# A change to a kernel

A Trainium2 kernel in raw Bass. Each change is traced through the code before it is run; then its result is given, and at the end why.

## The inputs

From the reference program:

~~~python
kernel_name = 'mk_xattn_seq_d4_seqx_r8_2d69d7'
~~~

The reference program's inputs, by name, type and shape:

~~~text
x: float32 [4, 512, 128]
ctx_1024: float32 [4, 154, 128]
itok_BxS2_4_31999: int32 [4, 154]
ctxb_2048x64: float32 [4, 154, 64]
L0_xattn_A: float32 [64, 64]
L0_xattn_Bmat: float32 [128, 64]
L0_xattn_Cmat: float32 [64, 128]
L0_xattn_W_in: float32 [128, 128]
L0_xattn_b_in: float32 [128]
L0_xattn_W_qkv: float32 [384, 128]
L0_xattn_b_qkv: float32 [384]
L0_xattn_W_o: float32 [128, 128]
L0_xattn_b_o: float32 [128]
L0_xattn_W_prog: float32 [128, 64]
L0_xattn_b_prog: float32 [128]
L0_xattn_g1: float32 [128]
L0_xattn_beta1: float32 [128]
L0_xattn_g2: float32 [128]
L0_xattn_beta2: float32 [128]
L1_xattn_W_qkv: float32 [384, 128]
L1_xattn_b_qkv: float32 [384]
L1_xattn_W_o: float32 [128, 128]
L1_xattn_b_o: float32 [128]
L1_xattn_ln_gamma: float32 [128]
L1_xattn_ln_beta: float32 [128]
L2_xattn_ln1_g: float32 [128]
L2_xattn_ln1_b: float32 [128]
L2_xattn_w_qkv: float32 [384, 128]
L2_xattn_w_prj1: float32 [128, 128]
L2_xattn_b_prj1: float32 [128]
L2_xattn_ln2_g: float32 [128]
L2_xattn_ln2_b: float32 [128]
L2_xattn_w_q: float32 [128, 128]
L2_xattn_w_kv: float32 [256, 128]
L2_xattn_w_prj2: float32 [128, 128]
L2_xattn_b_prj2: float32 [128]
L2_xattn_ln3_g: float32 [128]
L2_xattn_ln3_b: float32 [128]
L2_xattn_w_fc1: float32 [512, 128]
L2_xattn_b_fc1: float32 [512]
L2_xattn_w_fc2: float32 [128, 512]
L2_xattn_b_fc2: float32 [128]
L3_xattn_ln_g: float32 [128]
L3_xattn_ln_b: float32 [128]
L3_xattn_wq: float32 [128, 1024]
L3_xattn_bq: float32 [1024]
L3_xattn_wkv: float32 [128, 2048]
L3_xattn_bkv: float32 [2048]
L3_xattn_wo: float32 [1024, 128]
L3_xattn_bo: float32 [128]
~~~

## The kernel

This version passes the check below. Parts that the changes do not touch are left out, as marked.

~~~python
from contextlib import ExitStack
import numpy as np
import concourse.bass as bass
from concourse import mybir
F32 = mybir.dt.float32
BF16 = mybir.dt.bfloat16
ACT = mybir.ActivationFunctionType
ALU = mybir.AluOpType
AXX = mybir.AxisListType.X
B, T, D = 4, 512, 128
KV, KP = 154, 160
KL = KV - 128
C = 128
NCH = T // C
TOK = B * C
S = 64
HID = 512
EPS = 1e-5
HS3 = 64
# ... lines 20 to 22 left out
KPART = (0, 1, 2, 0, 1, 0)
NCOMBO = len(QPART)
class Layer:
    def __init__(self, name, heads, hd, own_keys=False, causal=False):
        self.name, self.heads, self.hd = name, heads, hd
        self.own_keys, self.causal = own_keys, causal
        self.packs = heads // 4
        self.wide = hd == HS3
        self.per_tile = 1 if hd == 16 else 2
    def leftover(self, c):
        return not self.own_keys and not (self.causal and c == 0)
    def units(self, c):
        out = [("left", 0, 0)] if self.leftover(c) else []
        blocks = range(c + 1) if self.own_keys else range(1)
        return out + [("full", p, k) for p in range(self.packs) for k in blocks]
# ... lines 38 to 41 left out
    def keys(self, c):
        if self.own_keys:
            return (c + 1) * C
        return KV if self.leftover(c) else C
# ... lines 46 to 53 left out
L0 = Layer("L0", 8, 16)
L1 = Layer("L1", 16, 8)
L2S = Layer("L2S", 16, 8, own_keys=True, causal=True)
L2X = Layer("L2X", 16, 8)
L3 = Layer("L3", 16, HS3, causal=True)
ORDER = [L0, L1, L2S, L2X, L3]
# ... lines 60 to 76 left out
    at, out = 0, {}
# ... lines 78 to 83 left out
        self.kind, self.args = kind, args
        self.g0, self.g1, self.mx, self.u, self.f, self.l, self.o = g0, g1, mx, u, f, l, o
        self.nm, self.sp, self.ld, self.ln, self.xd, self.fi, self.op = nm, sp, ld, ln, xd, fi, op
def make_plan():
    count = dict.fromkeys("g0 g1 mx u f l o nm sp ld ln xd fi op".split(), 0)
# ... lines 89 to 163 stand in the diff
        last_block = k == (c if layer.own_keys else 0)
# ... lines 165 to 243 stand in the diff
    ctx = ExitStack()
    def sb(name, shape, dt=F32):
        return ctx.enter_context(nc.sbuf_tensor(name, shape, dt))
    def sem(name):
        return ctx.enter_context(nc.semaphore(name))
    with ctx:
# ... lines 250 to 254 left out
        def P(name):
            for (at, _), t in zip(places, par):
                if name in at:
                    o, n = at[name]
                    return t[:, o:o + n]
            raise KeyError(name)
# ... lines 261 to 263 left out
        X = sb("residual", [128, NCH, B, D])
        Z = sb("normed", [128, B, D])
        XT = sb("normedT", [128, TOK])
        QF = sb("projected", [128, B * KP])
        SPL = sb("parts", [128, 3, B * KP], BF16)
        QS = sb("query_stack", [128, 2, 8, TOK], BF16)
# ... lines 270 to 279 stand in the diff
        early_at, n_early = columns(EARLY)
        EA = ARENA[:, 3 * T * B:3 * T * B + n_early]
        def early(name):
            o, n = early_at[name]
            return EA[:, o:o + n].rearrange("p (b n) -> p b n", b=B)
        VW = sb("values", [128, B * 16 * 16 + B * 4 * 128])
# ... lines 286 to 289 left out
        VAR = sb("values_arena", [128, B * 16 * 65])
        V0 = VAR[:, 0:B * 8 * 32].rearrange("p (b h n) -> p b h n", b=B, h=8)
        V0L = VAR[:, B * 8 * 32:2 * B * 8 * 32].rearrange("p (b k n) -> p b k n", b=B, k=2)
        VS = VAR[:, 0:B * NCH * 256].rearrange("p (b c h n) -> p b c h n", b=B, c=NCH, h=16)
        V3 = VAR[:, 0:B * 16 * 65].rearrange("p (b h n) -> p b h n", b=B, h=16)
        ZC = sb("normed_ctx", [128, B, KP])
        CT0, CT3 = VAR[:, 2 * B * 256:2 * B * 256 + B * KP].rearrange("p (b n) -> p b n", b=B), ZC
# ... lines 297 to 301 left out
        NMX = sb("negmax", [128, 2, 16])
        NMR = sb("negmax_rest", [128, 16])
        NM3 = sb("negmax_parts", [128, 2, 128], BF16)
        NMT = sb("negmaxT", [128, 2, 128], BF16)
        REC = sb("reciprocals", [128, 16])
        ST = sb("stats", [128, B, 6])
        MV = sb("mean_var", [128, B, 2])
        RS = sb("rstd", [128, 3, B])
        PM = sb("probs_sum", [128, B])
        SB = sb("scaled_bias", [128, 16])
        parts_dram = nc.dram_tensor("parts_dram", [3, 128, B * KP], BF16).ap()
        banks = [ctx.enter_context(nc.psum_tensor(f"bank{i}", [128, 512], F32)) for i in range(8)]
        MB, SBK, OB, G0, G1 = banks[0:2], banks[2:4], banks[4:6], banks[6], banks[7]
        early_in, consts_in, x_in = sem("early_loaded"), sem("consts_loaded"), sem("x_loaded")
        par_in = [sem(f"params_loaded{i}") for i in range(3)]
        stored, stacked, out_done = sem("parts_stored"), sem("stack_loaded"), sem("output_stored")
        g0_full, g0_free = sem("g0_full"), sem("g0_free")
        g1_full, g1_free = sem("g1_full"), sem("g1_free")
        mx_full, mx_free = sem("max_scores_full"), sem("max_scores_free")
        nm_ready = sem("negmax_ready")
        s_full, p_ready, pv_done, o_free = sem("scores_full"), sem("probs_ready"), sem("probs_used"), sem("attended_free")
        dve_step, pool_step = sem("dve_step"), sem("pool_step")
        var_ready, rstd_ready, z_ready = sem("var_ready"), sem("rstd_ready"), sem("z_ready")
        split_ready, operand_ready, fills, x_done = sem("split_ready"), sem("operand_ready"), sem("fills"), sem("x_done")
        bias_ready = sem("scaled_bias_ready")
        au_ready, silu_ready, y_ready, states_ready = sem("au_ready"), sem("silu_ready"), sem("y_ready"), sem("states_ready")
        def wait(eng, s, n):
            if n > 0:
                eng.wait_ge(s, n)
# ... lines 331 to 348 left out
        def _(sp):
# ... lines 350 to 352 left out
            sp.dma_start(con[:, :], consts_dram[:, :]).then_inc(consts_in, 16)
            for c in range(NCH):
# ... lines 355 to 368 stand in the diff
                        wait(sp, pv_done, last_use(layer))
                    for k in range(NCOMBO):
                        part = parts_dram[(QPART if what == "q" else KPART)[k], :, 0:n]
# ... lines 372 to 394 left out
        def _(pool):
            steps = [0]
            def link(ins):
                steps[0] += 1
                ins.then_inc(pool_step, 1)
                pool.wait_ge(pool_step, steps[0])
            def put(out, value):
                link(nc.gpsimd.memset(out, value))
            def last_put(out, value, n):
                nc.gpsimd.memset(out, value).then_inc(fills, 1)
                pool.wait_ge(fills, n)
            def ones_left(t, at, width, stride):
# ... lines 407 to 413 stand in the diff
                        put(QS[:, :, :, :].rearrange("p a g n -> p (a g n)").bitcast(F32), 0.0)
                        put(KAW[:, :], 0.0)
# ... lines 416 to 419 left out
                    elif name == "layer 1":
# ... lines 421 to 424 left out
                        for ones in ones_left(VAL, 8, 8, 32):
                            put(ones, 1.0)
# ... lines 427 to 448 stand in the diff
                        pool.wait_ge(fills, 1)
                    pool.wait_ge(var_ready, st.ln + 1)
                    nc.gpsimd.tensor_tensor(RS[0:p, 1, :], RS[0:p, 0, :], RS[0:p, 2, :], ALU.pow).then_inc(rstd_ready, 1)
        @block.tensor
        def _(pe):
            def mm(out, lhsT, rhs, start=True, stop=True):
                return nc.tensor.matmul(out, lhsT, rhs, start=start, stop=stop, skip_group_check=True)
# ... lines 456 to 461 left out
            for st in plan:
# ... lines 463 to 486 left out
                elif k == "own_values":
                    pe.wait_ge(g0_free, st.g0)
                    for b in range(B):
# ... lines 490 to 500 stand in the diff
                    parameters(f"{layer.name}wk")
                    src = operand(layer).rearrange("p b n -> p (b n)")
                    for half in range(2):
                        wait(pe, g1_free, st.g1 + half)
                        mm(G1[:, 0:2 * KP], P(f"{layer.name}wk"), src[:, half * 2 * KP:(half + 1) * 2 * KP]).then_inc(g1_full, 1)
# ... lines 506 to 519 stand in the diff
                        ins = mm(G0[:, b * D:(b + 1) * D], src[:, b, 0:128], w)
                    ins.then_inc(g0_full, 1)
                    pe.wait_ge(g0_free, st.g0 + 1)
                    n = layer.packs * layer.hd
                    for j in range(4):
                        wj = w.rearrange("p (k j d) -> p k j d", j=4, d=layer.hd)[:, :, j, :]
                        for b in range(B):
# ... lines 527 to 553 stand in the diff
                        o = (h - h0) * n
# ... lines 555 to 564 left out
                elif k == "negmaxT":
                    layer, b = st.args
                    pe.wait_ge(nm_ready, st.nm)
# ... lines 568 to 577 stand in the diff
                        for p in range(layer.packs):
# ... lines 579 to 586 left out
                    else:
                        for j in range(4):
# ... lines 589 to 592 left out
                            if layer.masked_block(c) == kb:
                                mm(out, K("identb"), K("maskT"), start=False, stop=False)
# ... lines 595 to 607 stand in the diff
                    if layer.own_keys:
# ... lines 609 to 682 left out
                elif k == "mlp2":
                    c = st.args[0]
                    pe.wait_ge(g1_free, st.g1)
# ... lines 686 to 697 stand in the diff
                                                  CTX3[:, (4 * half + t) * 128:(4 * half + t + 1) * 128], P("ident"))
                    ins.then_inc(g0_full, 1)
# ... lines 700 to 706 left out
        def _(act):
            def affine_copy(out, in_, bias=None, scale=1.0):
                if bias is None:
                    return nc.scalar.activation(out, in_, ACT.Copy, scale=scale)
                return nc.scalar.activation(out, in_, ACT.Identity, bias=bias, scale=scale)
            act.wait_ge(par_in[0], 16)
            act.wait_ge(par_in[1], 16)
            for st in plan:
                k = st.kind
                if k == "project":
# ... lines 717 to 724 left out
                    elif layer is L1:
                        act.wait_ge(bias_ready, 1)
                        bias = SB[:, 1:2]
# ... lines 728 to 739 stand in the diff
                    wait(act, g0_full, st.g0)
                    for half in range(2):
                        act.wait_ge(g1_full, st.g1 + half + 1)
# ... lines 743 to 763 stand in the diff
                        w = layer.packs * C
# ... lines 765 to 785 left out
                elif k == "scan":
                    for t in range(1, T):
                        c, col = divmod(t - 1, C)
                        act.wait_ge(y_ready, t)
                        nc.scalar.activation(ZT[0:S, t, :], MB[c % 2][0:S, col * B:(col + 1) * B], ACT.Silu)\
# ... lines 791 to 801 stand in the diff
            steps = [0]
            def link(ins):
                steps[0] += 1
                ins.then_inc(dve_step, 1)
                dve.wait_ge(dve_step, steps[0])
            def over_batches(row):
                return row.unsqueeze(1).broadcast_to([128, B, D])
# ... lines 809 to 821 left out
            for st in plan:
                k = st.kind
                if k == "ln":
                    what, c = st.args
                    p = 32 if what == "ctxl" else 128
                    src = X[:, c, :, :] if what == "x" else early(what)
# ... lines 828 to 833 stand in the diff
                    for b in range(B):
# ... lines 835 to 840 stand in the diff
                        ins = nc.vector.tensor_scalar(Z[0:p, b, :], src[0:p, b, :], MV[0:p, b, 0:1], RS[0:p, 1, b:b + 1],
# ... lines 842 to 858 left out
                elif k == "turn":
# ... lines 860 to 864 left out
                    else:
                        g, be = {L0: ("L0g1", "L0be1"), "u": ("L0g2", "L0be2"), L2S: ("L2g1", "L2b1"),
# ... lines 867 to 888 stand in the diff
                        .then_inc(g0_free, 1)
                    dve.wait_ge(g0_full, st.g0 + 2)
                    for j in range(4):
                        r = slice(32 * j, 32 * j + KL)
                        ins = nc.vector.tensor_copy(vl[r, :, :, 32 * j:32 * j + hd],
# ... lines 894 to 916 stand in the diff
                    nc.vector.tensor_reduce(NMX[:, b % 2, h0:h0 + n_h],
# ... lines 918 to 924 stand in the diff
                    split3([NM3[:, b % 2, 16 * s:16 * s + n] for s in range(3)], NMX[:, b % 2, 0:n], NMR[:, 0:n])\
                        .then_inc(nm_ready, 1)
                elif k == "attended1":
# ... lines 928 to 932 left out
                    nc.vector.tensor_tensor(CTK[:, b % 2, :].rearrange("p (h n) -> p h n", n=hd), w[:, :, 0:hd],
                                            REC[:, 0:n].unsqueeze(2).broadcast_to([128, n, hd]), ALU.mult).then_inc(g0_free, 1)
                elif k in ("back", "state_out", "mlp2"):
# ... lines 936 to 947 stand in the diff
                    link(nc.vector.tensor_tensor(X[:, c, :, :], Z[:, :, :], over_batches(P("L1g")), ALU.mult))
                    nc.vector.tensor_tensor(X[:, c, :, :], X[:, c, :, :], over_batches(P("L1b")), ALU.add).then_inc(x_done, 1)
# ... lines 950 to 960 left out
                                                ALU.add).then_inc(states_ready, 1)
# ... lines 962 to 968 stand in the diff
                    rec = REC[:, 4 * p:4 * p + 4]
                    link(nc.vector.reciprocal(rec, w[:, :, HS3]))
# ... lines 971 to 977 stand in the diff
                                            ALU.add).then_inc(g0_free, 1)
# ... lines 979 to 997 left out
    ctx = a["ctx_1024"]
# ... lines 999 to 1038 left out
        for n, cols in names:
# ... lines 1040 to 1047 left out
        for part in range(3):
            maxsel[16 * part + h, h] = 1
            leftsel[16 * part + h, h // 4, h % 4] = 1
    later = (r[None, :] > q[:, None])
    left = (r[:, None] % 32 > q[None, :])
# ... lines 1053 to 1064 left out
~~~

## The check

Each version is built for the chip and then run in the instruction-level simulator with its race detector on. The run must end, and the outputs must be finite and agree with the reference within bounds. A version can fail by a data race, a semaphore race, a deadlock, NaN or inf, wrong values, a read of memory that it has not written, or a refusal by the build. The simulator fills memory that was never written with NaN and refuses most reads of bytes that still belong to an earlier tile.

## Change 1, to the kernel above

~~~diff
--- before.py
+++ after.py
@@ -89,75 +89,89 @@
     plan = []
     ended = {}
     closed = [0]
+    needs = {}
+    fill_no = {}
+    todo, urgent = [], []
     def add(kind, *args, **events):
         plan.append(Step(kind, args, **count))
         for k, n in events.items():
             count[k] += n
-    def split(layer, what, i):
-        add("split", layer, what, i, sp=1, ld=layer.per_tile * NCOMBO)
-    def front(layer, i, c):
-        def norm():
-            if layer is not L1:
-                add("ln", "x", c, ln=1)
-        def project():
-            add("turn", layer, c, g0=1)
-            if layer is L3:
-                add("project3", c, g1=8)
-                return
-            add("project", layer, "q", g1=1)
-            split(layer, "q", i)
-            if layer.own_keys:
-                add("project", layer, "k", g1=1)
-                split(layer, "k", i)
-                add("own_values", c, g0=1)
-        return norm, project
-    def key_prep(layer):
-        if layer in (L0, L3):
-            add("operand", layer, op=1)
-        if layer is L3:
-            add("keys3", g1=16)
-        else:
+    def later(kind, *args, **events):
+        return lambda: add(kind, *args, **events)
+    def split(layer, what, i, fill):
+        add("split", layer, what, i, fill_no[fill], sp=1, ld=layer.per_tile * NCOMBO)
+    def norm(what, c):
+        return [later("ln", what, c), later("norm", what, c, ln=1)]
+    def project(layer, what, i, fill):
+        add("project", layer, what, g1=1)
+        split(layer, what, i, fill)
+        needs["stack", i] = count["ld"]
+    def own_values(i, c):
+        add("own_values", c, fill_no["own keys"], g0=1)
+        needs["values", i] = count["g0"]
+    def front(i):
+        layer, c = instances[i]
+        out = [] if layer is L1 else norm("x", c)
+        out.append(later("turn", layer, c, g0=1))
+        if layer is not L3:
+            out.append(lambda: project(layer, "q", i, "start"))
+        if layer.own_keys:
+            out += [lambda: project(layer, "k", i, "own keys"), lambda: own_values(i, c)]
+        return out
+    def project3(c, b):
+        def half(h):
+            add("project3", c, b, h, g1=1)
+            needs["queries", c, b] = count["g1"]
+        return [lambda: half(0), lambda: half(1)]
+    def key_prep(layer, fill):
+        def keys():
             add("keys", layer, g1=2)
-            split(layer, "k", 0)
-    def value_prep(layer):
-        add("values3" if layer is L3 else "values", layer, g0=12 if layer is L3 else 2)
-    def attention(layer, i, c, hooks):
+            split(layer, "k", 0, fill)
+            needs["keys", layer.name] = count["ld"]
+        return [keys]
+    def value_prep(layer, fill):
+        def values():
+            add("values", layer, fill_no[fill], g0=2)
+            needs["values", layer.name] = count["g0"]
+        return [values]
+    def keys3(t):
+        add("keys3", t, fill_no["layer 3"], g1=2)
+        needs["keys", L3.name] = count["g1"]
+    def values3(b, part):
+        add("values3", b, part, fill_no["layer 3"], g0=1)
+        needs["values", L3.name] = count["g0"]
+    def fill(name, pieces=1):
+        def piece(k):
+            add("fill", name, k, pieces, fi=int(k == pieces - 1))
+            fill_no[name] = count["fi"]
+        return [lambda k=k: piece(k) for k in range(pieces)]
+    def mlp(c):
+        return norm("x", c) + [later("turn", "mlp", c, g0=1), later("mlp1", c, g1=4), later("mlp2", c, g0=1, xd=1)]
+    def back(layer, c):
+        out = [later("back", layer, c, g0=1, xd=1)]
+        if layer is L0:
+            out += norm("x", c) + [later("turn", "u", c, g0=1), later("u1", g1=1), later("u2", c, g0=1)]
+        if layer is L1:
+            out += norm("x", c) + [later("affine", c, xd=1)]
+        if layer is L2X:
+            out += mlp(c)
+        return out
+    def maxima(batch, at, n):
+        i, layer, c, b = batch
         n_banks = len(layer.max_banks(c))
-        units = layer.units(c)
-        def maxima(b, at, n):
-            lo, hi = n_banks * at // n, n_banks * (at + 1) // n
-            for m in range(lo, hi):
-                add("max", layer, i, c, b, m, mx=1)
-        maxima(0, 0, 1)
-        add("negmax", layer, i, 0, nm=1)
-        add("negmaxT", layer, 0, g1=1)
-        held = None
-        for b in range(B):
-            for k, unit in enumerate(units):
-                full = unit[0] == "full"
-                add("score", layer, i, c, b, unit, u=1, f=int(full), l=int(not full))
-                scored = plan[-1]
-                if held is not None:
-                    attend(layer, c, *held)
-                if b + 1 < B:
-                    maxima(b + 1, k, len(units))
-                if not layer.wide:
-                    if b and k == 1:
-                        add("attended1", layer, b - 1, closed[0], g0=1)
-                    if b and k == 2:
-                        add("attended2", layer, b - 1, g1=1)
-                held = (b, unit, scored)
-            if b + 1 < B:
-                add("negmax", layer, i, b + 1, nm=1)
-                add("negmaxT", layer, b + 1, g1=1)
-            for hook in hooks.get(b, []):
-                hook()
-        attend(layer, c, *held)
-        ended[i] = count["f"]
-        if not layer.wide:
-            add("attended1", layer, B - 1, closed[0], g0=1)
-            add("attended2", layer, B - 1, g1=1)
-    def attend(layer, c, b, unit, scored):
+        for m in range(n_banks * at // n, n_banks * (at + 1) // n):
+            if layer.wide:
+                loads, g1 = 0, max(needs["queries", c, b], needs["keys", L3.name])
+            else:
+                loads, g1 = max(needs["stack", i], 0 if layer.own_keys else needs["keys", layer.name]), 0
+            add("max", layer, i, c, b, m, loads, g1, mx=1)
+    def negmax(batch):
+        add("negmax", batch[1], batch[3], nm=1)
+    def negmaxT(batch):
+        add("negmaxT", batch[1], batch[3], g1=1)
+        needs["negmax"] = count["g1"]
+    def attend(batch, unit, scored):
+        i, layer, c, b = batch
         if unit[0] == "left":
             return
         _, p, k = unit
@@ -165,79 +179,124 @@
         last_pack = p == layer.packs - 1
         closes = last_block and (layer.wide or last_pack)
         opens = k == 0 and (layer.wide or p == 0)
-        add("attend", layer, c, b, p, k, scored, opens, last_block, o=int(closes))
+        values = needs["values", i if layer.own_keys else layer.name]
+        add("attend", layer, c, b, p, k, scored, opens, last_block, values, o=int(closes))
         if closes:
             closed[0] = scored.f + 1
         if layer.wide:
             add("weigh3", c, b, p, closed[0])
+            if p % 2:
+                urgent.append(later("turn3", b, p // 2, count["o"], g0=1))
             if last_pack:
-                for half in range(2):
-                    add("turn3", b, half, g0=1)
-                add("out3", c, b, g0=1, xd=1)
-    def fill(name):
-        add("fill", name, fi=1)
-    fill("start")
-    add("ln", "ctx", 0, ln=1)
-    add("ctx_turn", 0, g0=1)
-    add("ln", "ctxl", 0, ln=1)
-    add("ctx_turn", 1, g0=1)
-    key_prep(L0)
-    value_prep(L0)
-    def state_input(c):
-        add("ln", "x", c, ln=1)
-        add("turn", "u", c, g0=1)
-        add("u1", g1=1)
-        add("u2", c, g0=1)
+                urgent.append(later("out3", c, b, g0=1, xd=1))
+    def run(first, end, tasks):
+        batches = [(i, *instances[i], b) for i in range(first, end) for b in range(B)]
+        maxima(batches[0], 0, 1)
+        negmax(batches[0])
+        negmaxT(batches[0])
+        held = before = None
+        for n, batch in enumerate(batches):
+            i, layer, c, b = batch
+            following = batches[n + 1] if n + 1 < len(batches) else None
+            todo.extend(tasks(i, b))
+            units = layer.units(c)
+            n_units = len(units)
+            spread = max(1, n_units - 2)
+            turned = needs["negmax"]
+            for k, unit in enumerate(units):
+                turn_now = following and k == n_units - 1
+                if turn_now and n_units > 3:
+                    negmaxT(following)
+                add("score", layer, i, c, b, unit, turned, u=1, f=int(unit[0] == "full"), l=int(unit[0] == "left"))
+                scored = plan[-1]
+                if turn_now and n_units <= 3:
+                    negmaxT(following)
+                if held is not None:
+                    attend(*held)
+                held = (batch, unit, scored)
+                if following and k < spread:
+                    maxima(following, k, spread)
+                    if k == spread - 1:
+                        negmax(following)
+                if urgent:
+                    urgent.pop(0)()
+                if before and not before[1].wide:
+                    if k == 1:
+                        add("attended1", before[1], before[3], closed[0], g0=1)
+                    if k == 2:
+                        add("attended2", before[1], before[3], g1=1)
+                        if before[3] == B - 1:
+                            first, *rest = back(before[1], before[2])
+                            urgent.append(first)
+                            todo.extend(rest)
+                slots = (B - b) * n_units - k
+                held_up = (b == 0 and k == 0) or (urgent and not before[1].wide)
+                for _ in range(0 if held_up else min(len(todo), max(1, -(-len(todo) // slots)))):
+                    todo.pop(0)()
+            if b == B - 1:
+                ended[i] = count["f"]
+            before = batch
+        attend(*held)
+        i, layer, c, b = before
+        if layer.wide:
+            while urgent:
+                urgent.pop(0)()
+        else:
+            add("attended1", layer, b, closed[0], g0=1)
+            add("attended2", layer, b, g1=1)
+            todo.extend(back(layer, c))
+    def flush():
+        while todo:
+            todo.pop(0)()
     instances = [(layer, c) for layer in ORDER for c in range(NCH)]
-    fronts = [front(layer, i, c) for i, (layer, c) in enumerate(instances)]
-    fronts[0][0]()
-    fronts[0][1]()
-    for i, (layer, c) in enumerate(instances):
-        hooks = {}
-        ahead = i + 1 < len(instances) and not (layer is L0 and c == NCH - 1) \
-            and not (layer is L2X and c == NCH - 1) and layer is not L3
-        if ahead:
-            hooks[0] = [fronts[i + 1][0]]
-            hooks[1] = [fronts[i + 1][1]]
+    at = {layer.name: NCH * n for n, layer in enumerate(ORDER)}
+    todo += fill("start")
+    for n, what in enumerate(("ctx", "ctxl")):
+        todo += norm(what, 0) + [later("ctx_turn", n, g0=1)]
+    todo.append(later("operand", L0, op=1))
+    todo += key_prep(L0, "start") + front(0) + value_prep(L0, "start")
+    flush()
+    def tasks0(i, b):
+        return front(i + 1) if b == 0 and i + 1 < NCH else []
+    run(0, NCH, tasks0)
+    todo += fill("layer 1") + key_prep(L1, "layer 1") + value_prep(L1, "layer 1")
+    flush()
+    add("scan")
+    for k in range(NCH):
+        add("state_out", k, g0=1, xd=1)
+    todo += front(at["L1"])
+    flush()
+    steps3 = [lambda t=t: keys3(t) for t in range(8)] + \
+        [lambda b=b, part=part: values3(b, part) for b in range(B) for part in range(3)]
+    def tasks1(i, b):
+        layer, c = instances[i]
+        if i + 1 == at["L3"]:
+            return front(i + 1) if b == B - 1 else steps3[(c - 1)::NCH - 1] if b == 0 else []
+        if b > 0:
+            return []
+        out = front(i + 1)
         if layer is L1 and c == 0:
-            hooks[3] = [lambda: fill("own keys")]
-            hooks[2] = [lambda: add("late_params")]
+            out += [later("late_params")] + fill("own keys", 6)
         if layer is L2S and c == 1:
-            hooks[2] = [lambda: key_prep(L2X)]
-            hooks[3] = [lambda: value_prep(L2X)]
+            out += key_prep(L2X, "layer 1") + value_prep(L2X, "layer 1")
         if layer is L2X and c == 0:
-            hooks[2] = [lambda: fill("layer 3")]
-            hooks[3] = [lambda: key_prep(L3)]
-        attention(layer, i, c, hooks)
-        if layer is not L3:
-            add("back", layer, c, g0=1, xd=int(layer is not L1))
-        if layer is L1:
-            add("ln", "x", c, ln=1)
-            add("affine", c, xd=1)
-        if layer is L0:
-            state_input(c)
-        if layer is L0 and c == NCH - 1:
-            fill("layer 1")
-            key_prep(L1)
-            value_prep(L1)
-            add("scan")
-            for k in range(NCH):
-                add("state_out", k, g0=1, xd=1)
-            fronts[i + 1][0]()
-            fronts[i + 1][1]()
-        if layer is L2X and c == NCH - 1:
-            fill("layer 3 left")
-            value_prep(L3)
-            for k in range(NCH):
-                add("ln", "x", k, ln=1)
-                add("turn", "mlp", k, g0=1)
-                add("mlp1", k, g1=4)
-                add("mlp2", k, g0=1, xd=1)
-            fronts[i + 1][0]()
-            fronts[i + 1][1]()
-        if layer is L3 and c < NCH - 1:
-            fronts[i + 1][0]()
-            fronts[i + 1][1]()
+            out += fill("layer 3", 6) + [later("operand", L3, op=1)]
+        if layer is L2X and c > 0:
+            out += steps3[(c - 1)::NCH - 1]
+        return out
+    run(at["L1"], at["L3"], tasks1)
+    for b in range(B):
+        urgent += project3(0, b)
+    while urgent:
+        urgent.pop(0)()
+    def tasks3(i, b):
+        c = instances[i][1]
+        out = project3(c, B - 1) if b == 0 and c else []
+        if c + 1 < NCH:
+            out += front(i + 1) if b == 0 else project3(c + 1, b - 1)
+        return out
+    run(at["L3"], len(instances), tasks3)
+    flush()
     return plan, dict(count), ended
 def build(nc, x_dram, early_dram, params_dram, consts_dram, out_dram):
     plan, total, ended = make_plan()
@@ -270,10 +329,11 @@
         Q3 = QS[:, :, :, :].rearrange("p a g n -> p (a g n)").bitcast(F32).rearrange("p (g n) -> p g n", g=8)
         KAW = sb("key_stack", [128, 16 * B * KP // 2])
         KA = KAW[:, :].bitcast(BF16).rearrange("p (h n) -> p h n", h=16)
-        V3L = KAW[:, 0:B * 4 * 260].rearrange("p (b k n) -> p b k n", b=B, k=4)
-        ARENA = sb("own_key_stack", [128, 16 * B * T // 2])
-        KS = ARENA[:, :].bitcast(BF16).rearrange("p (c h n) -> p c h n", c=NCH, h=16)
+        ARENA = sb("own_key_stack", [128, 16 * B * T // 2 + 64])
+        KS = ARENA[:, 0:16 * B * T // 2].bitcast(BF16).rearrange("p (c h n) -> p c h n", c=NCH, h=16)
         K3 = ARENA[:, 0:16 * B * KP].rearrange("p (h n) -> p h n", h=16)
+        V3L = ARENA[:, 16 * B * KP:16 * (B * KP + 260)].rearrange("p (b k n) -> p b k n", b=B, k=4)
+        HT = ARENA[:, 16 * (B * KP + 260):16 * (B * KP + 260) + 4 * TOK].rearrange("p (j n) -> p j n", j=4)
         UT = ARENA[:, 0:T * B].rearrange("p (t b) -> p t b", b=B)
         ZT = ARENA[:, T * B:2 * T * B].rearrange("p (t b) -> p t b", b=B)
         SS = ARENA[:, 2 * T * B:3 * T * B].rearrange("p (b t) -> p b t", b=B)
@@ -355,14 +415,14 @@
                 sp.dma_start(X[:, c, :, :], x_dram[:, c * C:(c + 1) * C, :].rearrange("b t f -> t b f")).then_inc(x_in, 16)
             for st in plan:
                 if st.kind == "split":
-                    layer, what, i = st.args
+                    layer, what, i, filled = st.args
                     n = TOK if what == "q" or layer.own_keys else B * KP
                     rows = layer.hd
                     sp.wait_ge(split_ready, st.sp + 1)
                     wait(sp, stacked, 16 * st.ld)
                     sp.dma_start(parts_dram[:, :, 0:n].rearrange("s p n -> p s n"), SPL[:, :, 0:n]).then_inc(stored, 16)
                     sp.wait_ge(stored, 16 * (st.sp + 1))
-                    wait(sp, fills, st.fi)
+                    sp.wait_ge(fills, filled)
                     if what == "q":
                         wait(sp, pv_done, ended.get(i - 2, 0))
                     elif not layer.own_keys:
@@ -407,7 +467,8 @@
                 return [t[32 * j:32 * j + KL, :, :, j * stride + at:j * stride + at + width] for j in range(4)]
             for st in plan:
                 if st.kind == "fill":
-                    name, n = st.args[0], st.fi + 1
+                    name, piece, pieces = st.args
+                    n = st.fi + 1
                     if name == "start":
                         put(RS[:, 2, :], -0.5)
                         put(NM3[:, :, :], 0.0)
@@ -427,22 +488,27 @@
                         pool.wait_ge(g0_free, st.g0)
                         last_put(ZT[0:S, 0, :], 0.0, n)
                     elif name == "own keys":
-                        pool.wait_ge(g0_full, st.g0)
-                        pool.wait_ge(x_done, st.xd)
-                        pool.wait_ge(pv_done, st.f - 1)
-                        put(VS[:, :, :, :, 8:16].rearrange("p b c h n -> p (b c h) n"), 1.0)
-                        last_put(ARENA[:, :], 0.0, n)
+                        if piece == 0:
+                            pool.wait_ge(g0_full, st.g0)
+                            pool.wait_ge(x_done, st.xd)
+                            put(VS[:, :, :, :, 8:16].rearrange("p b c h n -> p (b c h) n"), 1.0)
+                        w = ARENA.shape[1] // pieces
+                        part = ARENA[:, piece * w:ARENA.shape[1] if piece == pieces - 1 else (piece + 1) * w]
+                        if piece < pieces - 1:
+                            put(part, 0.0)
+                        else:
+                            last_put(part, 0.0, n)
                     elif name == "layer 3":
-                        pool.wait_ge(pv_done, st.f - 3)
-                        put(V3[:, :, :, 64:65], 1.0)
-                        last_put(ARENA[:, 0:16 * B * KP], 0.0, n)
-                    elif name == "layer 3 left":
-                        pool.wait_ge(pv_done, st.f)
-                        put(V3L[:, :, :, :], 0.0)
-                        ones = ones_left(V3L, HS3, 1, 65)
-                        for o in ones[:-1]:
-                            put(o, 1.0)
-                        last_put(ones[-1], 1.0, n)
+                        if piece == 0:
+                            pool.wait_ge(pv_done, ended[3 * NCH - 1])
+                            put(V3[:, :, :, 64:65], 1.0)
+                        w = 16 * (B * KP + 260) // pieces
+                        put(ARENA[:, piece * w:16 * (B * KP + 260) if piece == pieces - 1 else (piece + 1) * w], 0.0)
+                        if piece == pieces - 1:
+                            ones = ones_left(V3L, HS3, 1, 65)
+                            for o in ones[:-1]:
+                                put(o, 1.0)
+                            last_put(ones[-1], 1.0, n)
                 elif st.kind == "ln":
                     p = 32 if st.args[0] == "ctxl" else 128
                     if st.ln == 0:
@@ -490,11 +556,14 @@
                         ins = mm(G0[:, b * D:(b + 1) * D], XT[:, b * C:(b + 1) * C], P("L2Swv"))
                     ins.then_inc(g0_full, 1)
                 elif k == "project3":
-                    pe.wait_ge(g0_free, st.g0)
+                    c, b, half = st.args
+                    pe.wait_ge(g0_free, st.g0)
+                    pe.wait_ge(g1_free, st.g1)
                     parameters("L3wq")
-                    for t in range(8):
-                        pe.wait_ge(g1_free, st.g1 + t)
-                        mm(G1[:, :], P("L3wq")[:, t * 128:(t + 1) * 128], XT[:, :]).then_inc(g1_full, 1)
+                    for t in range(4):
+                        w = (4 * half + t) * 128
+                        ins = mm(G1[:, t * C:(t + 1) * C], P("L3wq")[:, w:w + 128], XT[:, b * C:(b + 1) * C])
+                    ins.then_inc(g1_full, 1)
                 elif k == "keys":
                     layer = st.args[0]
                     wait(pe, operand_ready, st.op)
@@ -506,14 +575,13 @@
                 elif k == "keys3":
                     pe.wait_ge(operand_ready, st.op)
                     parameters("L3wk")
-                    src = CT3[:, :, :].rearrange("p b n -> p (b n)")
-                    for t in range(8):
-                        for half in range(2):
-                            pe.wait_ge(g1_free, st.g1 + 2 * t + half)
-                            mm(G1[:, 0:2 * KP], P("L3wk")[:, t * 128:(t + 1) * 128],
-                               src[:, half * 2 * KP:(half + 1) * 2 * KP]).then_inc(g1_full, 1)
+                    src, t = CT3[:, :, :].rearrange("p b n -> p (b n)"), st.args[0]
+                    for half in range(2):
+                        pe.wait_ge(g1_free, st.g1 + half)
+                        mm(G1[:, 0:2 * KP], P("L3wk")[:, t * 128:(t + 1) * 128],
+                           src[:, half * 2 * KP:(half + 1) * 2 * KP]).then_inc(g1_full, 1)
                 elif k == "values":
-                    layer = st.args[0]
+                    layer, _ = st.args
                     src, w = operand(layer), P(f"{layer.name}wv")
                     wait(pe, g0_free, st.g0)
                     for b in range(B):
@@ -527,27 +595,23 @@
                             ins = mm(G0[32 * j:32 * j + 32, b * n:(b + 1) * n], src[:, b, 128:KP], wj)
                     ins.then_inc(g0_full, 1)
                 elif k == "values3":
-                    g = st.g0
+                    b, part, _ = st.args
                     w = P("L3wv")
-                    for b in range(B):
-                        for half in range(2):
-                            pe.wait_ge(g0_free, g)
-                            mm(G0[:, :], CT3[:, b, 0:128], w[:, half * 512:(half + 1) * 512]).then_inc(g0_full, 1)
-                            g += 1
-                        pe.wait_ge(g0_free, g)
+                    pe.wait_ge(g0_free, st.g0)
+                    if part < 2:
+                        ins = mm(G0[:, :], CT3[:, b, 0:128], w[:, part * 512:(part + 1) * 512])
+                    else:
                         for j in range(4):
                             wj = w.rearrange("p (k j d) -> p k j d", j=4, d=HS3)[:, :, j, :]
                             ins = mm(G0[32 * j:32 * j + 32, 0:256], CT3[:, b, 128:KP], wj)
-                        ins.then_inc(g0_full, 1)
-                        g += 1
+                    ins.then_inc(g0_full, 1)
                 elif k == "max":
-                    layer, i, c, b, m = st.args
+                    layer, i, c, b, m, loads, g1 = st.args
                     h0, n_h = layer.max_banks(c)[m]
                     n = layer.keys(c)
-                    if b == 0 and m == 0:
-                        wait(pe, stacked, 16 * st.ld)
-                        wait(pe, g1_free, st.g1)
-                        wait(pe, fills, st.fi)
+                    if m == 0:
+                        wait(pe, stacked, 16 * loads)
+                        wait(pe, g1_free, g1)
                     wait(pe, mx_free, st.mx - 1)
                     bank = MB[st.mx % 2]
                     for h in range(h0, h0 + n_h):
@@ -568,10 +632,10 @@
                     pe.wait_ge(g1_free, st.g1)
                     mm(G1[:, 0:C], NM3[:, b % 2, :], K("identb")).then_inc(g1_full, 1)
                 elif k == "score":
-                    layer, i, c, b, unit = st.args
+                    layer, i, c, b, unit, turned = st.args
                     kind, p, kb = unit
                     if unit == layer.units(c)[0]:
-                        pe.wait_ge(g1_free, st.g1)
+                        pe.wait_ge(g1_free, turned)
                     wait(pe, p_ready, st.u - 1)
                     bank = SBK[st.u % 2]
                     if kind == "left":
@@ -595,13 +659,12 @@
                             ins = mm(out, K("maxsel")[:, h * 128:(h + 1) * 128], NMT[:, b % 2, :], start=False)
                     ins.then_inc(s_full, 1)
                 elif k == "attend":
-                    layer, c, b, p, kb, scored, opens, last = st.args
+                    layer, c, b, p, kb, scored, opens, last, values = st.args
                     pe.wait_ge(p_ready, scored.u + 1)
                     if opens:
                         wait(pe, o_free, st.o - 1)
                         if b == 0:
-                            pe.wait_ge(g0_free, st.g0)
-                            wait(pe, fills, st.fi)
+                            pe.wait_ge(g0_free, values)
                     bank = OB[st.o % 2]
                     left = layer.leftover(c)
                     pr, pl = PR[:, scored.f % 3, :], PL[:, (scored.l - 1) % 2, p * C:(p + 1) * C]
@@ -686,12 +749,12 @@
                     pe.wait_ge(g0_free, st.g0)
                     for b in range(B):
                         for j in range(4):
-                            ins = mm(G0[:, b * D:(b + 1) * D], Q3[:, 4 * (c % 2) + j, b * C:(b + 1) * C],
+                            ins = mm(G0[:, b * D:(b + 1) * D], HT[:, j, b * C:(b + 1) * C],
                                      P("fc2")[:, j * 128:(j + 1) * 128], start=j == 0, stop=j == 3)
                     ins.then_inc(g0_full, 1)
                 elif k == "turn3":
-                    b, half = st.args
-                    pe.wait_ge(o_free, st.o)
+                    b, half, packs = st.args
+                    pe.wait_ge(o_free, packs)
                     pe.wait_ge(g0_free, st.g0)
                     for t in range(4):
                         ins = nc.tensor.transpose(G0[:, t * C:(t + 1) * C],
@@ -728,12 +791,14 @@
                     affine_copy(QF[:, 0:TOK], G1[:, :], bias, float(layer.hd) ** -0.5 if what == "q" else 1.0)\
                         .then_inc(g1_free, 1)
                 elif k == "project3":
-                    act.wait_ge(pv_done, st.f)
-                    act.wait_ge(g0_full, st.g0)
+                    c, b, half = st.args
                     act.wait_ge(bias_ready, 2)
-                    for t in range(8):
-                        act.wait_ge(g1_full, st.g1 + t + 1)
-                        affine_copy(Q3[:, t, :], G1[:, :], SB[:, 2 + t:3 + t], HS3 ** -0.5).then_inc(g1_free, 1)
+                    act.wait_ge(g1_full, st.g1 + 1)
+                    for t in range(4):
+                        u = 4 * half + t
+                        ins = affine_copy(Q3[:, u, b * C:(b + 1) * C], G1[:, t * C:(t + 1) * C],
+                                          SB[:, 2 + u:3 + u], HS3 ** -0.5)
+                    ins.then_inc(g1_free, 1)
                 elif k == "keys":
                     layer = st.args[0]
                     wait(act, split_ready, st.sp)
@@ -743,21 +808,21 @@
                         affine_copy(QF[:, half * 2 * KP:(half + 1) * 2 * KP], G1[:, 0:2 * KP],
                                     None if layer is L2X else P(f"{layer.name}bk")).then_inc(g1_free, 1)
                 elif k == "keys3":
-                    act.wait_ge(fills, st.fi)
+                    t, filled = st.args
+                    act.wait_ge(fills, filled)
                     act.wait_ge(par_in[2], 16)
-                    for t in range(8):
-                        for half in range(2):
-                            act.wait_ge(g1_full, st.g1 + 2 * t + half + 1)
-                            cols = slice(half * 2 * KP, (half + 1) * 2 * KP)
-                            affine_copy(K3[0:64, 2 * t, cols], G1[0:64, 0:2 * KP], P("L3bk")[0:64, t:t + 1])
-                            affine_copy(K3[64:128, 2 * t + 1, cols], G1[64:128, 0:2 * KP], P("L3bk")[64:128, t:t + 1])\
-                                .then_inc(g1_free, 1)
+                    for half in range(2):
+                        act.wait_ge(g1_full, st.g1 + half + 1)
+                        cols = slice(half * 2 * KP, (half + 1) * 2 * KP)
+                        affine_copy(K3[0:64, 2 * t, cols], G1[0:64, 0:2 * KP], P("L3bk")[0:64, t:t + 1])
+                        affine_copy(K3[64:128, 2 * t + 1, cols], G1[64:128, 0:2 * KP], P("L3bk")[64:128, t:t + 1])\
+                            .then_inc(g1_free, 1)
                 elif k == "negmaxT":
                     layer, b = st.args
                     act.wait_ge(g1_full, st.g1 + 1)
                     affine_copy(NMT[:, b % 2, :], G1[:, 0:C]).then_inc(g1_free, 1)
                 elif k == "score":
-                    layer, i, c, b, unit = st.args
+                    layer, i, c, b, unit, _ = st.args
                     act.wait_ge(s_full, st.u + 1)
                     if unit[0] == "left":
                         wait(act, pv_done, st.f - layer.packs)
@@ -791,11 +856,10 @@
                             .then_inc(silu_ready, 1)
                 elif k == "mlp1":
                     c = st.args[0]
-                    act.wait_ge(pv_done, st.f)
                     act.wait_ge(g0_full, st.g0)
                     for j in range(4):
                         act.wait_ge(g1_full, st.g1 + j + 1)
-                        nc.scalar.activation(Q3[:, 4 * (c % 2) + j, :], G1[:, :], ACT.Gelu, bias=P("bfc1")[:, j:j + 1])\
+                        nc.scalar.activation(HT[:, j, :], G1[:, :], ACT.Gelu, bias=P("bfc1")[:, j:j + 1])\
                             .then_inc(g1_free, 1)
         @block.vector
         def _(dve):
@@ -828,6 +892,7 @@
                     if what == "x":
                         dve.wait_ge(x_in, 16 * NCH)
                         wait(dve, x_done, st.xd)
+                    wait(dve, z_ready, st.ln)
                     for b in range(B):
                         ins = nc.vector.bn_stats(ST[0:p, b, :], src[0:p, b, :])
                     link(ins)
@@ -835,6 +900,10 @@
                         ins = nc.vector.bn_aggr(MV[0:p, b, :], ST[0:p, b, :])
                     link(ins)
                     nc.vector.tensor_scalar(RS[0:p, 0, :], MV[0:p, :, 1], EPS, None, ALU.add).then_inc(var_ready, 1)
+                elif k == "norm":
+                    what, c = st.args
+                    p = 32 if what == "ctxl" else 128
+                    src = X[:, c, :, :] if what == "x" else early(what)
                     dve.wait_ge(rstd_ready, st.ln + 1)
                     wait(dve, g0_full, st.g0)
                     for b in range(B):
@@ -867,22 +936,22 @@
                                  L2X: ("L2g2", "L2b2"), "mlp": ("L2g3", "L2b3"), L3: ("L3g", "L3b")}[what]
                         nc.vector.tensor_scalar(XT[:, :], G0[:, :], P(g), P(be), ALU.mult, ALU.add).then_inc(g0_free, 1)
                 elif k == "split":
-                    layer, what, i = st.args
+                    layer, what, i, _ = st.args
                     n = TOK if what == "q" or layer.own_keys else B * KP
                     dve.wait_ge(g1_free, st.g1)
                     wait(dve, stored, 16 * st.sp)
                     split3([SPL[:, s, 0:n] for s in range(3)], QF[:, 0:n], QF[:, 0:n]).then_inc(split_ready, 1)
                 elif k == "own_values":
-                    c = st.args[0]
+                    c, filled = st.args
                     dve.wait_ge(g0_full, st.g0 + 1)
-                    dve.wait_ge(fills, st.fi)
+                    dve.wait_ge(fills, filled)
                     nc.vector.tensor_copy(VS[:, :, c, :, 0:8], G0[:, :].rearrange("p (b h n) -> p b h n", b=B, h=16))\
                         .then_inc(g0_free, 1)
                 elif k == "values":
-                    layer = st.args[0]
+                    layer, filled = st.args
                     v, vl = v_ops(layer)
                     hd, n = layer.hd, layer.packs * layer.hd
-                    dve.wait_ge(fills, st.fi)
+                    dve.wait_ge(fills, filled)
                     wait(dve, pv_done, last_use(layer))
                     dve.wait_ge(g0_full, st.g0 + 1)
                     nc.vector.tensor_copy(v[:, :, :, 0:hd], G0[:, :].rearrange("p (b h n) -> p b h n", b=B, n=hd))\
@@ -894,23 +963,20 @@
                                                     G0[r, 0:B * n].rearrange("p (b k n) -> p b k n", b=B, n=hd))
                     ins.then_inc(g0_free, 1)
                 elif k == "values3":
-                    g = st.g0
-                    dve.wait_ge(fills, st.fi)
-                    for b in range(B):
-                        for half in range(2):
-                            dve.wait_ge(g0_full, g + 1)
-                            nc.vector.tensor_copy(V3[:, b, 8 * half:8 * half + 8, 0:HS3],
-                                                  G0[:, :].rearrange("p (h n) -> p h n", h=8)).then_inc(g0_free, 1)
-                            g += 1
-                        dve.wait_ge(g0_full, g + 1)
+                    b, part, filled = st.args
+                    dve.wait_ge(fills, filled)
+                    dve.wait_ge(g0_full, st.g0 + 1)
+                    if part < 2:
+                        ins = nc.vector.tensor_copy(V3[:, b, 8 * part:8 * part + 8, 0:HS3],
+                                                    G0[:, :].rearrange("p (h n) -> p h n", h=8))
+                    else:
                         for j in range(4):
                             r = slice(32 * j, 32 * j + KL)
                             ins = nc.vector.tensor_copy(V3L[r, b, :, 65 * j:65 * j + HS3],
                                                         G0[r, 0:256].rearrange("p (k n) -> p k n", k=4))
-                        ins.then_inc(g0_free, 1)
-                        g += 1
+                    ins.then_inc(g0_free, 1)
                 elif k == "max":
-                    layer, i, c, b, m = st.args
+                    layer, i, c, b, m, _, _ = st.args
                     h0, n_h = layer.max_banks(c)[m]
                     n = layer.keys(c)
                     dve.wait_ge(mx_full, st.mx + 1)
@@ -918,7 +984,7 @@
                                             MB[st.mx % 2][:, 0:n_h * n].rearrange("p (h n) -> p h n", h=n_h),
                                             AXX, ALU.max, negate=True).then_inc(mx_free, 1)
                 elif k == "negmax":
-                    layer, i, b = st.args
+                    layer, b = st.args
                     dve.wait_ge(mx_free, st.mx)
                     wait(dve, fills, 1)
                     n = layer.heads
@@ -936,12 +1002,10 @@
                     c = st.args[-1]
                     bias = {"state_out": "L0bprog", "mlp2": "bfc2"}.get(k) or f"{st.args[0].name}bo"
                     dve.wait_ge(g0_full, st.g0 + 1)
-                    link(nc.vector.tensor_tensor(X[:, c, :, :], G0[:, :].rearrange("p (b n) -> p b n", b=B), X[:, c, :, :], ALU.add))
-                    ins = nc.vector.tensor_tensor(X[:, c, :, :], X[:, c, :, :], over_batches(P(bias)), ALU.add)
-                    ins.then_inc(g0_free, 1)
+                    nc.vector.tensor_tensor(X[:, c, :, :], G0[:, :].rearrange("p (b n) -> p b n", b=B), X[:, c, :, :], ALU.add)\
+                        .then_inc(g0_free, 1)
                     dve.wait_ge(g0_free, st.g0 + 1)
-                    if not (k == "back" and st.args[0] is L1):
-                        nc.vector.tensor_copy(REC[:, 0:1], MV[:, 0, 0:1]).then_inc(x_done, 1)
+                    nc.vector.tensor_tensor(X[:, c, :, :], X[:, c, :, :], over_batches(P(bias)), ALU.add).then_inc(x_done, 1)
                 elif k == "affine":
                     c = st.args[0]
                     dve.wait_ge(z_ready, st.ln)
@@ -962,7 +1026,7 @@
                 elif k == "weigh3":
                     c, b, p, closed = st.args
                     dve.wait_ge(pv_done, closed)
-                    if p == 0:
+                    if p % 2 == 0:
                         dve.wait_ge(g0_full, st.g0)
                     w = OB[(st.o - 1) % 2][:, 0:260].rearrange("p (h n) -> p h n", h=4)
                     wait(dve, o_free, st.o - 2)
@@ -971,7 +1035,7 @@
                     nc.vector.tensor_tensor(CTX3[:, p * 256:(p + 1) * 256].rearrange("p (h n) -> p h n", h=4), w[:, :, 0:HS3],
                                             rec.unsqueeze(2).broadcast_to([128, 4, HS3]), ALU.mult).then_inc(o_free, 1)
                 elif k == "turn3":
-                    b, half = st.args
+                    b, half, _ = st.args
                     dve.wait_ge(g0_full, st.g0 + 1)
                     nc.vector.tensor_tensor(C3T[:, 4 * half:4 * half + 4, :], G0[:, :].rearrange("p (t n) -> p t n", t=4),
                                             P("L3bv")[:, 4 * half:4 * half + 4].unsqueeze(2).broadcast_to([128, 4, C]),
~~~

### Trace

**1. Hunks in order.**
- Planner: `front`, `key_prep`, `value_prep`, `fill` and `back` become task lists; `run` pipelines across instances through `todo` and `urgent`; `needs` and `fill_no` hold explicit wait values.
- Buffers: `ARENA` grows by 64 columns; `V3L` moves there from `KAW`; new `HT`.
- SP: split waits `filled`.
- Pool: own-keys and layer-3 fills come in pieces, with some waits removed.
- PE: `project3`, `keys3` and `values3` are cut into pieces; `max`, `score`, `attend` and `turn3` take explicit values.
- ACT: `project3` and `mlp1` lose `pv_done` waits; MLP output goes to `HT`.
- DVE: `ln` is split into `ln` and `norm`; `back` increments `g0_free` earlier; `weigh3` waits at even p.

**2. Arena bounds.** Width is 16·4·512/2 + 64 = 16448. K3 ends at 16·640 = 10240, V3L at 16·900 = 14400 (4160 = 4·4·260), HT at 14400 + 2048 = 16448. They are disjoint and in bounds. KS takes 0:16384. Growth is 256 bytes per partition, too small to total without the parameter sizes.

**3. Fill pieces.** Own keys: w = 16448//6 = 2741, and the last piece runs to 16448. Layer 3: w = 2400, six pieces make 14400. Only the last piece increments `fills`, by `fi=int(k == pieces - 1)`. Does a consumer capture `fill_no` after an early piece? Own keys are filled in L1 c=0; the first user is L2S c=0's front, in L1 c=3. Layer 3 is filled in L2X c=0 and `keys3` starts at c=1. Each instance drains `todo`, since slots is 1 at its last unit. Both captures see the final count.

**4. Removed Pool wait.** Own keys no longer waits on `pv_done`. VS overlays L0's values, and ARENA overlays the scan states. `g0_full` at `st.g0` comes from PE work after every L0 attend and state_out matmul; the Trainium skill's TensorE page says matmuls complete in program order. `x_done` at `st.xd` covers the vector writes. Layer 3 waits `ended[3*NCH - 1]`, the L2S total; its last attend is emitted at k=0 of the next batch, before any task is popped. No cycle.

**5. Stack waits.** `wait(pe, stacked, 16 * loads)` may name fewer loads than are issued. Could later DMA increments meet it? SP holds each new split on `wait(sp, stacked, 16 * st.ld)`, so later loads start only after all earlier ones land. The skill's warning about two DMAs sharing a semaphore is met at the split boundary.

**6. Are `needs` set before use?** `maxima(following)` runs at b=3 for the next instance.
- L0, c>0: the front is four tasks; b=0 pops at k=1 (k=2 is held by the urgent back), b=1 pops three. All four are done by b=1.
- L1 c=3: six tasks; b=0 pops at k=1, 3, 4 and b=1 pops the rest.
- L2S c=0, four units: k=1, 3, then four more at b=1.
- L3 c=0, the tight case: `todo` starts with back, ln, norm, turn, mlp1, mlp2, then ln, norm, turn. b=0 pops three; b=1 pops turn, mlp1, mlp2, ln; b=2 pops norm, turn and both halves of project3(1,0). Maxima of (1,0) begin at b=3 k=0, so the key exists just in time. Project3(1,1) and (1,2) are emitted at b=3.
- L3 c=1: project3(1,3) is first at b=0, and its maxima come at b=2.

**7. XT lifetime.** Does mlp(3)'s turn destroy L3's first XT? L3's first front drains at L2X c=3 b=3, project3(0,·) runs from `urgent` straight after the run, and mlp(3) is still in `todo`. Later, project3(c,3) precedes front(c+1) in the list. DVE writes XT only after a later PE transpose. Order holds.

**8. Q3 overwrites.** ACT dropped `pv_done`. Project3(c+1,b-1) is emitted after batch b-1's last score; ACT waits `g1_full` from a PE matmul later than those scores. For c=0, Q3 overlays QS, whose readers are earlier PE matmuls too. The next read waits `max(needs["queries", c, b], needs["keys", L3.name])`.

**9. HT.** Written after `g1_full`; KS readers are earlier PE work and the arena fill precedes through the `fills` waits. `mlp2` waits `pe.wait_ge(g1_free, st.g1)`, which includes mlp1's four. The next mlp1 matmuls follow mlp2 on PE.

**10. ln and norm.** Only `norm` adds `ln=1`, so both see the same `st.ln`; Pool raises `rstd_ready` to st.ln+1 at `ln`. A second `ln` waits `z_ready`, protecting MV and RS. `norm` waits `g0_full` before rewriting Z. `src` is defined again there.

**11. Back.** The bias add waits `g0_free` st.g0+1, which its own first add posts, then posts `x_done`. L1 now has two increments, and its plan has xd=1 twice. Does a reader of X rely on `g0_free` alone? The printed `ln` uses `x_done`; PE's turn lines and the late-parameter handler are left out.

**12. Maxima and scores.** `turned` is read at batch start, after the previous batch's negmaxT. NMT slot b%2 is rewritten only after the older batch's scores on PE. L0 has three units, so spread is 1 and negmaxT follows the last score. DVE's negmax is earlier in the plan, so no cyclic wait.

**13. Attended and L3 tail.** At k=1 `closed[0]` still belongs to the previous batch, because no current unit closes yet. Turn3 stores `count["o"]` after its odd pack. With four units, turn3 half 1 pops at k=0 and out3 at k=1, before the next half 0 at k=2; C3T and CTX3 hold. The `weigh3` wait at p=0 and p=2 covers each half.

**14. V3 and K3 values.** The slices 0::3, 1::3, 2::3 cover all 20 steps by the end of L2X. `needs` keeps the last count. DVE and ACT wait on the fill before writing, and PE waits `g0_free` at b=0 and `g1_free` at m=0.

**15. Weighing.** No printed line yields a fault. The riskiest access is the ACT write to Q3 without `pv_done`, closed by `act.wait_ge(g1_full, st.g1 + 1)` on a PE stream that completes in order. The remaining risk is the unseen handlers: late parameters, operand, turn. The forecast is a pass.

Verdict before the run: it passes the check (chance of passing: 75 in 100).

### Result

The version passed the check.

## Why change 1 passed

A near version failed with a data race:

~~~text
RaceCondition: Single-core race (core 0)
WRITE(reciprocals) without proper synchronization with prior op WRITE(reciprocals) which is DVE instruction #1360, but this WRITE is only synchronized with DVE instructions through #1359.
Prior Instruction I-18966 : DVE TensorCopy wait:S[g0_free]>=133 out=[dt.float32@reciprocals_set:[[16, 128], [1, 1]]] in=[dt.float32@mean_var_set:[[8, 128], [1, 1]]]  update:S[x_done]++1
Current Instruction I-18972 : DVE Reciprocal wait:S[g0_full]>=134 out=[dt.float32@reciprocals_set:[[16, 128], [1, 16]]] in=[dt.float32@bank6_set+8:[[512, 128], [32, 16]]]  update:S[dve_step]++1
~~~

From that version to this one (the hunks that bear on the fault; 4 others are left out):

~~~diff
--- before.py
+++ after.py
@@ -149,5 +149,5 @@
         return norm("x", c) + [later("turn", "mlp", c, g0=1), later("mlp1", c, g1=4), later("mlp2", c, g0=1, xd=1)]
     def back(layer, c):
-        out = [later("back", layer, c, g0=1, xd=int(layer is not L1))]
+        out = [later("back", layer, c, g0=1, xd=1)]
         if layer is L0:
             out += norm("x", c) + [later("turn", "u", c, g0=1), later("u1", g1=1), later("u2", c, g0=1)]
@@ -998,10 +1003,8 @@
                     bias = {"state_out": "L0bprog", "mlp2": "bfc2"}.get(k) or f"{st.args[0].name}bo"
                     dve.wait_ge(g0_full, st.g0 + 1)
-                    link(nc.vector.tensor_tensor(X[:, c, :, :], G0[:, :].rearrange("p (b n) -> p b n", b=B), X[:, c, :, :], ALU.add))
-                    ins = nc.vector.tensor_tensor(X[:, c, :, :], X[:, c, :, :], over_batches(P(bias)), ALU.add)
-                    ins.then_inc(g0_free, 1)
+                    nc.vector.tensor_tensor(X[:, c, :, :], G0[:, :].rearrange("p (b n) -> p b n", b=B), X[:, c, :, :], ALU.add)\
+                        .then_inc(g0_free, 1)
                     dve.wait_ge(g0_free, st.g0 + 1)
-                    if not (k == "back" and st.args[0] is L1):
-                        nc.vector.tensor_copy(REC[:, 0:1], MV[:, 0, 0:1]).then_inc(x_done, 1)
+                    nc.vector.tensor_tensor(X[:, c, :, :], X[:, c, :, :], over_batches(P(bias)), ALU.add).then_inc(x_done, 1)
                 elif k == "affine":
                     c = st.args[0]
~~~

The easiest place to break was the `x_done` signal after a residual add. The near version posted it from a dummy copy, `nc.vector.tensor_copy(REC[:, 0:1], MV[:, 0, 0:1]).then_inc(x_done, 1)`, so `REC` gained a writer whose own signal is only `x_done`. The message names that copy, I-18966, and a Reciprocal, I-18972, that writes 16 columns of `reciprocals` and waits only `S[g0_full]>=134`. It is likely `attended1` of a 16-head, width-8 layer. The rule comes from the message: even two writes of the same bytes on one DVE queue need a wait or an explicit drain that covers the first, and the checker knew DVE only through #1359.

In the kernel before the change the same copy stood. There `back` directly followed the attention, so the next instance's `negmax` came before the next Reciprocal, and its `dve.wait_ge(mx_free, st.mx)` waits on DVE reductions issued after the copy. In some places an `ln` with `wait(dve, x_done, st.xd)` came first too, but not in all: no `ln` stands between the `back` of L2X c=2 and the Reciprocals of L2X c=3. Deferred tasks in the near version let `attended1` follow the copy before any such wait.

This version drops the copy. The bias add itself posts: `over_batches(P(bias)), ALU.add).then_inc(x_done, 1)`. The first add releases `g0_free`, and the second waits `dve.wait_ge(g0_free, st.g0 + 1)`. `REC` is not touched, and X's next printed `ln` waits `x_done`. As L1 now posts too, the plan has `xd=1` for every `back`.

On a chip. No chip run of this version is shown, and a pass in the simulator leaves that open.

The trace in hindsight. The forecast was right. Step 11 came nearest to deciding it: it followed the first add, its `g0_free`, the second add and `x_done`, and counted L1's two increments. It never noticed that the removed line also wrote `REC`, so the risk that the near version shows was left unnamed. Of the steps, none is false. Recounted: 16448//6 = 2741, the ends 10240, 14400 and 16448, and the L3 pops of three, four and four, which put both halves of `project3(1,0)` before the maxima at b=3. Step 11 left the turn and late-parameter handlers unseen, and step 5 leans on SP loading code that is partly left out. The pass settles both only for the simulator.

To carry over. When work is deferred past other instructions on the same engine, list every scratch tile that a signal-only instruction writes and check that a wait or an explicit drain that covers that write still comes before its next writer. Where the last real write can post the semaphore itself, as the bias add does here, the scratch write disappears.
